# A change to a kernel

A Trainium2 kernel in Tile. Each change is traced through the code before it is run; then its result is given, and at the end why.

## The inputs

The reference program's inputs, by name, type and shape:

~~~text
x: float32 [64, 32, 256]
itok_B_1_198: int32 [64]
itok_B_0_7: int32 [64]
itok_B_0_6: int32 [64]
itok_B_0_15: int32 [64]
L0_cond_weights: float32 [200, 32, 32]
L0_attn_Wq: float32 [2048, 256]
L0_attn_Wk: float32 [2048, 256]
L0_attn_Wv: float32 [2048, 256]
L0_attn_Wg: float32 [2048, 256]
L0_attn_Wo: float32 [256, 2048]
L0_attn_Ws1: float32 [16, 256]
L0_attn_Ws2: float32 [1024, 16]
L0_attn_bs2: float32 [1024]
L0_attn_g_norm_weight: float32 [128]
L0_cond2_Wg: float32 [256, 1024]
L0_cond2_Wu: float32 [256, 1024]
L0_cond2_Wd: float32 [1024, 256]
L0_cond2_Ag: float32 [8, 256, 16]
L0_cond2_Bg: float32 [8, 16, 1024]
L0_cond2_Au: float32 [8, 256, 16]
L0_cond2_Bu: float32 [8, 16, 1024]
L0_cond2_Ad: float32 [8, 1024, 16]
L0_cond2_Bd: float32 [8, 16, 256]
L0_ffn_w1: float32 [682, 256]
L0_ffn_w3: float32 [682, 256]
L0_ffn_w2: float32 [256, 682]
L1_cond_W: float32 [256, 256]
L1_cond_A: float32 [8, 16, 256]
L1_cond_Bm: float32 [8, 256, 16]
L1_cond_scalings: float32 [8]
L1_attn_W_qkv: float32 [256, 768]
L1_attn_b_qkv: float32 [768]
L1_attn_W_dense: float32 [256, 256]
L1_attn_b_dense: float32 [256]
L1_cond2_W: float32 [16, 256, 256]
L1_cond2_b: float32 [16, 256]
L1_ffn_w_gate_up: float32 [1408, 256]
L1_ffn_w_down: float32 [256, 704]
~~~

## The kernel

This version passes the check below. Parts that the changes do not touch are left out, as marked.

~~~python
from contextlib import ExitStack
import numpy as np
import concourse.bass as bass
import concourse.tile as tile
from concourse import mybir
from concourse._compat import with_exitstack
F32 = mybir.dt.float32
I32 = mybir.dt.int32
AF = mybir.ActivationFunctionType
ALU = mybir.AluOpType
AX = mybir.AxisListType
P = 128
B = 64
T = 32
D = 256
NG = 16
ROUND = 12582912.0
_CONST = {}
_NCONST = 0
for _name, _n in (
    ("ident", 128), ("pair", 64), ("cos", 32), ("sin", 32), ("cos4", 4),
    ("sin4", 4), ("causal", 32), ("blk4", 4), ("blk8", 8), ("quad", 4), ("p_mod32", 1), ("p", 1), ("p_mod16", 1),
    ("row16", 1), ("head2", 2), ("out_row", 1),
):
    _CONST[_name] = (_NCONST, _NCONST + _n)
    _NCONST += _n
_IDX = {"cond_tok": (0, 16), "lora": (16, 80), "lora2": (80, 144), "expert": (144, 208), "expert_tok": (208, 224)}
_NIDX = 224
def _constants():
# ... lines 30 to 32 left out
    def put(name, a):
        lo, hi = _CONST[name]
        c[:, lo:hi] = np.asarray(a, f).reshape(P, hi - lo)
    same = p[:, None] // T == p[None, :] // T
    tri = (same & (p[:, None] <= p[None, :])).astype(f)
# ... lines 38 to 49 left out
    put("causal", np.where(np.arange(T)[None, :] > (p % T)[:, None], f(-1e30), f(0)))
    put("blk4", (p[:, None] // T == np.arange(4)[None, :]))
    put("blk8", (p[:, None] // 16 == np.arange(8)[None, :]))
    put("quad", (p[:, None] // 16 % 4 == np.arange(4)[None, :]))
# ... lines 54 to 56 left out
    put("out_row", p // 32 * 256 + p // 16 % 2 * 128 + p % 16)
    put("row16", p % 32 == 16)
    put("head2", (p[:, None] // 16 % 2 == np.arange(2)[None, :]))
    return c
@with_exitstack
def mk_kernel(
    ctx: ExitStack,
    tc: tile.TileContext,
    x_in, consts, idxs, condw, wqT, wkT, wvT, wgT, woT, ws1T, ws2T, gnw,
    cg, cu, cd, ag, bg, au, bu, ad, bd,
    f1T, f3T, f2T,
# ... lines 68 to 71 left out
):
    nc = tc.nc
    MULT, ADD, SUB, MAX, MIN = ALU.mult, ALU.add, ALU.subtract, ALU.max, ALU.min
    ctx.enter_context(tc.manual_schedule())
    keep = ctx.enter_context(tc.tile_pool(name="keep", bufs=1))
    psum = ctx.enter_context(tc.tile_pool(name="psum", bufs=8, space=bass.MemoryType.PSUM))
    def bank():
        return psum.tile([P, 512], F32, tag="ps", name="ps")
    ct = keep.tile([P, _NCONST], F32, tag="ct", name="ct")
    it = keep.tile([P, _NIDX], I32, tag="it", name="it")
    nc.sync.dma_start(out=it, in_=idxs)
    nc.sync.dma_start(out=ct, in_=consts)
    def const(name):
        lo, hi = _CONST[name]
        return ct[:, lo:hi]
    ident = const("ident")
    xq = [keep.tile([P, 2, D], F32, tag=f"x{q}", name=f"x{q}") for q in range(8)]
    def load_x(first, last):
        for q in range(first, last):
            nc.sync.dma_start(
                out=xq[q], in_=x_in[q * 256 : (q + 1) * 256, :].rearrange("(g p) f -> p g f", p=P)
            )
    load_x(0, 2)
    xg = [xq[g // 2][:, g % 2, :] for g in range(NG)]
    itf = keep.tile([P, _NIDX], F32, tag="itf", name="itf")
    def idx(name, of=itf):
        lo, hi = _IDX[name]
        return of[:, lo:hi]
    cidx = keep.tile([P, NG], I32, tag="cidx", name="cidx")
    nc.vector.tensor_copy(idx("cond_tok"), idx("cond_tok", it))
    nc.vector.tensor_scalar(cidx, idx("cond_tok"), 32.0, const("p_mod32"), MULT, ADD)
    scal = keep.tile([P, 1], F32, tag="scal", name="scal")
    gnwt = keep.tile([P, 1], F32, tag="gnwt", name="gnwt")
    ones = keep.tile([P, P], F32, tag="ones", name="ones")
    mhalf = keep.tile([P, 8], F32, tag="mhalf", name="mhalf")
    eidx = keep.tile([P, B], I32, tag="eidx", name="eidx")
    aidx = keep.tile([P, B], I32, tag="aidx", name="aidx")
    bidx = keep.tile([P, B], I32, tag="bidx", name="bidx")
    didx = keep.tile([P, NG], I32, tag="didx", name="didx")
    didf = keep.tile([P, NG], F32, tag="didf", name="didf")
    lidx = keep.tile([P, 8], I32, tag="lidx", name="lidx")
    lidf = keep.tile([P, 8], F32, tag="lidf", name="lidf")
    fold = keep.tile([P, P], F32, tag="fold", name="fold")
    def small_tables():
        rest = slice(_IDX["lora"][0], _NIDX)
        nc.vector.tensor_copy(itf[:, rest], it[:, rest])
        nc.vector.tensor_scalar(eidx, idx("expert"), 128.0, const("p"), MULT, ADD)
        nc.vector.tensor_scalar(aidx, idx("lora"), 128.0, const("p"), MULT, ADD)
        nc.vector.tensor_scalar(bidx, idx("lora"), 16.0, const("out_row"), MULT, ADD)
        folded = idx("expert")[:, :32]
        nc.vector.tensor_reduce(folded, ident.rearrange("p (r c) -> p c r", r=4), AX.X, ADD)
        nc.vector.tensor_copy(
            fold.rearrange("p (r c) -> p r c", r=4), folded.unsqueeze(1).to_broadcast([P, 4, 32])
        )
        own = idx("lora").rearrange("p (g b) -> p g b", b=4)
        of_group = keep.tile([P, NG, 4], F32, tag="m6", name="of_group")
        nc.vector.tensor_tensor(of_group, own, const("blk4").unsqueeze(1).to_broadcast([P, NG, 4]), MULT)
        nc.vector.tensor_reduce(didf, of_group, AX.X, ADD)
        nc.vector.tensor_scalar(didx, didf, 16.0, const("p_mod16"), MULT, ADD)
        nc.vector.tensor_scalar(idx("lora2", it), idx("lora2"), 128.0, const("p"), MULT, ADD)
        of_chunk = keep.tile([P, 8, 8], F32, tag="m6", name="of_chunk")
        nc.vector.tensor_tensor(
            of_chunk, idx("lora2").rearrange("p (c b) -> p c b", b=8),
            const("blk8").unsqueeze(1).to_broadcast([P, 8, 8]), MULT,
        )
        nc.vector.tensor_reduce(lidf, of_chunk, AX.X, ADD)
        nc.vector.tensor_scalar(lidx, lidf, 16.0, const("p_mod16"), MULT, ADD)
    slots = ctx.enter_context(tc.tile_pool(name="slots", bufs=10))
    def slot(name, shape):
        return slots.tile(shape, F32, tag="slot", name=name)
    kept = ctx.enter_context(tc.tile_pool(name="kept", bufs=1))
    f1 = kept.tile([P, 2, 768], F32, tag="f1", name="f1")
    f3 = kept.tile([P, 2, 768], F32, tag="f3", name="f3")
    f2w = kept.tile([P, 6, D], F32, tag="f2w", name="f2w")
    f13 = kept.tile([P, 2, P], F32, tag="f13", name="f13")
    guT = kept.tile([P, 2, 1408], F32, tag="guT", name="guT")
    dnT = kept.tile([P, 6, D], F32, tag="dnT", name="dnT")
    def largest(s, r, v):
        nc.vector.tensor_reduce(s, v, AX.X, MAX, apply_absolute_value=True)
        nc.vector.tensor_scalar(s, s, 1.0 / 127.0, 1e-8, MULT, MAX)
        nc.vector.reciprocal(r, s)
    def rounded(v, s, r):
        nc.vector.tensor_scalar(v, v, r, ROUND, MULT, ADD)
        nc.vector.tensor_scalar(v, v, ROUND, 127.0, SUB, MIN)
        nc.vector.tensor_scalar(v, v, -127.0, s, MAX, MULT)
    def prepare(pool):
        for t, src in ((f1, f1T), (f3, f3T), (f2w, f2T)):
            nc.scalar.dma_start(out=t, in_=src.rearrange("(c p) f -> p c f", p=P))
        nc.gpsimd.memset(dnT[:64, 5, :], 0.0)
        rows = [(wgu[k * P : (k + 1) * P, :], D) for k in range(11)]
        rows += [(wdown[k * P : (k + 1) * P, :], 704) for k in range(2)]
        tiles = {}
        def load_row(k):
            if k < len(rows):
                src, n = rows[k]
                t = pool.tile([P, n], F32, tag=f"row{n}", name=f"row{n}", bufs=2 if n == D else 1)
                nc.scalar.dma_start(out=t, in_=src)
                tiles[k] = t
        for t in (f1, f3, f2w):
            flat = t.rearrange("p c f -> p (c f)")
            part = pool.tile([P, 1], F32, tag="part", name="part")
# ... lines 173 to 177 left out
            s = pool.tile([P, 1], F32, tag="tsc", name="tsc")
            nc.vector.tensor_scalar(s, ps[:, :1], 1.0 / (682 * 256), None, MULT)
            r = pool.tile([P, 1], F32, tag="trc", name="trc")
# ... lines 181 to 192 left out
        for k, (_, n) in enumerate(rows):
            t = tiles.pop(k)
            s = pool.tile([P, 1], F32, tag="qs", name="qs")
            r = pool.tile([P, 1], F32, tag="qr", name="qr")
# ... lines 197 to 217 left out
            if k != 10:
                load_row(k + 2 if k < 10 else k + 1)
    def load(to, src):
        nc.sync.dma_start(out=to, in_=src)
        return to
# ... lines 223 to 245 left out
    dram = ctx.enter_context(tc.tile_pool(name="dram", bufs=1, space=bass.MemoryType.DRAM))
    alora = dram.tile([8 * P, 192], F32, tag="alora", name="alora")
    blora = dram.tile([8 * P, 2 * P], F32, tag="blora", name="blora")
    alin = dram.tile([8 * P, 32], F32, tag="alin", name="alin")
    blin = dram.tile([P, D], F32, tag="blin", name="blin")
    own_in = dram.tile([8 * P, D], F32, tag="own_in", name="own_in")
    own_out = dram.tile([8 * P, D], F32, tag="own_out", name="own_out")
    def tabulate():
        def ways_in(table, src, lo, rows):
            to = table.rearrange("(a p) v -> p a v", p=P)
            with nc.allow_non_contiguous_dma(reason="ranks of an adapter"):
                nc.sync.dma_start(
                    out=to[:, :, lo : lo + 16], in_=src[rows, :].rearrange("p (a i) -> p a i", i=16)
                )
        def every_other(k):
            return slice(k, D, 2)
# ... lines 262 to 264 left out
        def staged():
            return first.tile([P, D], F32, tag="sg", name="staged", bufs=2)
# ... lines 267 to 286 left out
        for i, src in enumerate((ag, au)):
# ... lines 288 to 302 left out
    first = ctx.enter_context(tc.tile_pool(name="first", bufs=1))
    chunks = [{} for _ in range(8)]
    def two(ap):
        return ap.rearrange("p (g f) -> p g f", g=2)
    def turned(of, name, pool, bufs=None, groups=(0, 1), to=None):
        ps = bank()
        for gi in groups:
            for c in range(2):
                nc.tensor.transpose(
                    ps[:, c * 256 + gi * P : c * 256 + (gi + 1) * P], of(gi, c), ident
                )
        t = pool.tile([P, 2, 256], F32, tag=name, name=name, bufs=bufs) if to is None else to
        cols = slice(groups[0] * P, (groups[-1] + 1) * P)
        nc.scalar.copy(t[:, :, cols], ps.rearrange("p (c t) -> p c t", c=2)[:, :, cols])
        return t
    def of_batch(m, ch):
        return m[:, ch * 8 : ch * 8 + 8].unsqueeze(2).to_broadcast([P, 8, T])
    def by_batch(ap):
        return ap.rearrange("p (b t) -> p b t", t=T)
    def tokens_in(ch):
        c = chunks[ch]
        third = ch % 3 == 2
        c["xT"] = turned(
            lambda gi, k: xq[ch][:, gi, :].rearrange("p (i two) -> p two i", two=2)[:, k, :],
            "xT3" if third else "xT", w if third else first, 1 if third else 2,
        )
    def tokens_back(ch):
        ps = bank()
        for gi in range(2):
            for k in range(2):
                nc.tensor.transpose(
                    ps[:, gi * 256 + k * P : gi * 256 + (k + 1) * P],
                    chunks[ch]["xT"][:, k, gi * P : (gi + 1) * P], ident,
                )
        nc.scalar.copy(
            xq[ch].rearrange("p g (i two) -> p g two i", two=2), ps.rearrange("p (g two i) -> p g two i", g=2, two=2)
        )
    def gather(to, table, at, held):
        if held:
            row = first.tile([P, 1], I32, tag="at", name="at", bufs=16)
            nc.vector.tensor_copy(row, at)
            at = row
        nc.gpsimd.indirect_dma_start(
            out=to, out_offset=None, in_=table, in_offset=bass.IndirectOffsetOnAxis(ap=at, axis=0)
        )
    def way_in(b):
        return mlp["ag", b // 4][:, b % 4 * 192 : (b % 4 + 1) * 192]
    def fetch_in(ch, b, held=True):
        gather(way_in(b), alora, aidx[:, ch * 8 + b : ch * 8 + b + 1], held)
    def way_out(b):
        return mlp["bx", b // 4][:, b % 4 * 256 : (b % 4 + 1) * 256]
    def fetch_out(ch, b, held=True):
        gather(way_out(b), blora, bidx[:, ch * 8 + b : ch * 8 + b + 1], held)
    def fetch_down(ch, gi, held=True):
        g = ch * 2 + gi
        gather(bdt[:, gi, :], bd, didx[:, g : g + 1], held)
    def fetch_linear(ch):
        rows = slice(ch * P, (ch + 1) * P)
        load(mlp["la"].rearrange("p j c i -> p (j c i)"), own_in[rows, :])
        load(mlp["lbt"], own_out[rows, :])
    def adapters_in(ch):
        c = chunks[ch]
        ps = bank()
        for gi in range(2):
# ... lines 367 to 374 left out
        c["u1"] = u1 = first.tile([P, 2, 4, T], F32, tag="sg", name="u1", bufs=2)
# ... lines 376 to 379 left out
    def adapters_spread(ch):
        c = chunks[ch]
        ps = bank()
# ... lines 383 to 385 left out
        u = first.tile([P, 2, 256], F32, tag="u", name="u")
# ... lines 387 to 391 left out
        c["hT"] = first.tile([P, 8, 256], F32, tag="hT", name="hT")
    def gate_up(ch, k):
        c = chunks[ch]
        part = slice(k % 4 * P, (k % 4 + 1) * P)
        ps = bank()
        c["gu", k] = ps
        for i, name in enumerate(("cgt", "cut")):
            for j in range(2):
                nc.tensor.matmul(
                    ps[:, i * 256 : (i + 1) * 256], lhsT=mlp[name, k // 4][:, j, part],
                    rhs=c["xT"][:, j, :], start=(i == 0 and j == 0), stop=False,
                )
    def gate_up_adapters(ch, g):
        c = chunks[ch]
        banks = [c.pop(("gu", 4 * g + r)) for r in range(4)]
# ... lines 407 to 415 left out
        for b, ps in enumerate(banks):
            sg = first.tile([P, 256], F32, tag="sg", name="sg", bufs=2)
            nc.scalar.activation(sg, ps[:, :256], AF.Silu)
            nc.vector.tensor_tensor(c["hT"][:, 4 * g + b, :], ps[:, 256:], sg, MULT)
    def down_adapters(ch):
        c = chunks[ch]
        ps = bank()
        for gi in range(2):
# ... lines 424 to 434 left out
    def down(ch):
        c = chunks[ch]
        ps = bank()
# ... lines 438 to 449 left out
        yT = big.tile([P, 2, 256], F32, tag="yT", name="yT")
        nc.scalar.copy(yT.rearrange("p c t -> p (c t)"), ps)
        c["yT"] = yT
        c["gT"] = first.tile([P, 8, 256], F32, tag="hT", name="gT")
        nc.gpsimd.memset(c["gT"][64:, 5, :], 0.0)
    def ffn_up(ch, k):
        c = chunks[ch]
        yT, gT = c["yT"], c["gT"]
        ps = bank()
        sg = first.tile([P, 256], F32, tag="sg", name="sg", bufs=2)
# ... lines 460 to 475 left out
    def ffn_down(ch):
        c = chunks[ch]
        ps = bank()
        for k in range(6):
            for i in range(2):
                nc.tensor.matmul(
                    ps[:, i * 256 : (i + 1) * 256], lhsT=f2w[:, k, i::2], rhs=c["gT"][:, k, :],
                    start=(k == 0 and i == 0), stop=(k == 5 and i == 1),
                )
        x = c["xT"].rearrange("p c t -> p (c t)")
        nc.vector.tensor_tensor(x, ps, x, ADD)
    def linear_adapters(ch):
        c = chunks[ch]
        ps = bank()
# ... lines 490 to 495 left out
        xa = big.tile([P, 2, 2, T], F32, tag="xa", name="xa")
        nc.vector.tensor_tensor(
            xa, ps[:, :64].rearrange("p (b t) -> p b t", b=2).unsqueeze(1).to_broadcast([P, 2, 2, T]),
            const("quad").rearrange("p (a b) -> p a b", a=2).unsqueeze(3).to_broadcast([P, 2, 2, T]), MULT,
        )
        c["xa"] = xa
    def linear(ch):
        c = chunks[ch]
        banks = [bank(), bank()]
        for gi in range(2):
# ... lines 506 to 511 left out
        for i in range(2):
            for gi in range(2):
                rows = slice(64 * gi, 64 * gi + 64)
                nc.tensor.matmul(
                    banks[gi][:, i * P : (i + 1) * P], lhsT=mlp["lbt"][rows, i * P : (i + 1) * P],
                    rhs=c["xa"][rows, :, :, :].rearrange("p a b t -> p (a b t)"), start=False, stop=(i == 1),
                )
        eT = big.tile([P, 2, 256], F32, tag="eT", name="eT", bufs=2)
        for gi in range(2):
            nc.scalar.copy(
                eT[:, :, gi * P : (gi + 1) * P], banks[gi][:, :256].rearrange("p (c t) -> p c t", c=2)
            )
        c["eT"] = eT
    with ExitStack() as s1:
        p1 = s1.enter_context(tc.tile_pool(name="p1", bufs=1))
        work = s1.enter_context(tc.tile_pool(name="work", bufs=2))
        preparing = prepare(s1.enter_context(tc.tile_pool(name="rows", bufs=2)))
        weights = {}
        def load_weights(hq, names=("wq", "wk", "wv", "wg", "wo")):
            got = weights.setdefault(hq, [])
            for name, src in (("wq", wqT), ("wk", wkT), ("wv", wvT), ("wg", wgT)):
                if name not in names:
                    continue
                t = slot(name, [P, 2, 512])
                cols = slice(hq * 512, (hq + 1) * 512)
                if name in ("wv", "wg"):
                    nc.sync.dma_start(out=t, in_=src[:, cols].rearrange("(c p) f -> p c f", p=P))
                else:
                    for c in range(2):
                        halves = src[c * P : (c + 1) * P, cols].rearrange(
                            "p (h half r) -> p half h r", h=4, half=2
                        )
                        for half in range(2):
                            nc.sync.dma_start(
                                out=t[:, c, half * 256 : (half + 1) * 256].rearrange(
                                    "p (h r) -> p h r", h=4
                                ),
                                in_=halves[:, half, :, :],
                            )
                got.append(t)
            if "wo" in names:
                t = slot("wo", [P, 4, D])
                nc.sync.dma_start(
                    out=t, in_=woT[hq * 512 : (hq + 1) * 512, :].rearrange("(h p) m -> p h m", p=P)
                )
                got.append(t)
        def scale_wo(hq):
            t = weights[hq][4]
            nc.vector.tensor_scalar(t, t, gnwt, None, MULT)
        ws1c = p1.tile([P, 2, 16], F32, tag="ws1c", name="ws1c")
        nc.sync.dma_start(out=ws1c, in_=ws1T.rearrange("(c p) r -> p c r", p=P))
        load_weights(0, ("wq", "wk"))
        ws2 = p1.tile([P, 1024], F32, tag="ws2", name="ws2")
        for i in range(4):
            nc.sync.dma_start(out=ws2[32 * i : 32 * i + 17, :], in_=ws2T)
        load_x(2, 4)
        load_weights(0, ("wv", "wg"))
        load_x(4, 8)
        nc.sync.dma_start(out=gnwt, in_=gnw)
        load_weights(0, ("wo",))
        nc.sync.dma_start(out=scal, in_=lscal)
        load_weights(1)
        ws1 = p1.tile([P, 2, 4, 32], F32, tag="ws1", name="ws1")
        nc.vector.memset(ws1, 0.0)
        cwt = p1.tile([P, NG, T], F32, tag="cwt", name="cwt")
        def gather_cond(q):
            for g in range(q * 4, q * 4 + 4):
                nc.gpsimd.indirect_dma_start(
                    out=cwt[:, g, :], out_offset=None, in_=condw,
                    in_offset=bass.IndirectOffsetOnAxis(ap=cidx[:, g : g + 1], axis=0),
                )
        hsT = [p1.tile([P, 2, 512], F32, tag=f"hsT{q}", name=f"hsT{q}") for q in range(4)]
        def condition(q):
            banks = [bank(), bank()]
            for gi in range(4):
                g = q * 4 + gi
                w4 = work.tile([P, 4, T], F32, tag="w4", name="w4")
                nc.vector.tensor_tensor(
                    w4,
                    cwt[:, g, :].unsqueeze(1).to_broadcast([P, 4, T]),
                    const("blk4").unsqueeze(2).to_broadcast([P, 4, T]),
                    MULT,
                )
                for c in range(2):
                    nc.tensor.matmul(
                        banks[c][:, gi * P : (gi + 1) * P],
                        lhsT=xg[g][:, c * P : (c + 1) * P],
                        rhs=w4.rearrange("p a b -> p (a b)"),
                        start=True, stop=True,
                    )
            for c in range(2):
                nc.scalar.copy(hsT[q][:, c, :], banks[c])
        rT = [p1.tile([P, 512], F32, tag=f"rT{q}", name=f"rT{q}") for q in range(4)]
        def low_rank(q):
            ps = bank()
            for c in range(2):
                nc.tensor.matmul(
                    ps, lhsT=ws1[:, c, :, :].rearrange("p i r -> p (i r)"), rhs=hsT[q][:, c, :],
                    start=(c == 0), stop=(c == 1),
                )
            nc.scalar.activation(rT[q], ps, AF.Identity, bias=const("row16"))
        gather_cond(0)
        gather_cond(1)
        nc.gpsimd.memset(mhalf, -0.5)
        nc.gpsimd.memset(ones, 1.0)
        condition(0)
        for i in range(4):
            nc.vector.tensor_copy(ws1[:, :, i, :16], ws1c)
        low_rank(0)
        cosb = const("cos").unsqueeze(1).to_broadcast([P, 16, T])
        sinb = const("sin").unsqueeze(1).to_broadcast([P, 16, T])
        steps = [(hq, q) for hq in range(4) for q in range(8)]
        state = [{} for _ in steps]
        def at(i):
            hq, q = steps[i]
            return hq, q, weights[hq], hsT[q // 2], (q % 2) * 256, state[i]
        def project_qk(i, which, pr):
            hq, q, w, hs, lo, s = at(i)
            wt = w[0 if which == "q" else 1]
            ps = bank()
            for half in range(2):
                for c in range(2):
                    nc.tensor.matmul(
                        ps[:, half * 256 : (half + 1) * 256],
                        lhsT=wt[:, c, half * 256 + pr * P : half * 256 + (pr + 1) * P],
                        rhs=hs[:, c, lo : lo + 256], start=(c == 0), stop=(c == 1),
                    )
            a = work.tile([P, 2, 256], F32, tag="ra", name="ra")
            b = work.tile([P, 2, 256], F32, tag="rb", name="rb")
            def by_t(ap):
                return ap.rearrange("p (b t) -> p b t", t=T)
            nc.vector.tensor_tensor(by_t(a.rearrange("p h t -> p (h t)")), by_t(ps), cosb, MULT)
            nc.vector.tensor_tensor(by_t(b.rearrange("p h t -> p (h t)")), by_t(ps), sinb, MULT)
            t = work.tile([P, 2, 256], F32, tag=f"{which}T", name=f"{which}T", bufs=2)
            nc.gpsimd.tensor_tensor(t[:, 0, :], a[:, 0, :], b[:, 1, :], SUB)
            nc.gpsimd.tensor_tensor(t[:, 1, :], a[:, 1, :], b[:, 0, :], ADD)
            s[which, pr] = t
        def by_parity(ap):
            return ap.rearrange("p (r e d) -> p r e d", r=2, e=2)
        def project_vg(i, which):
            hq, q, w, hs, lo, s = at(i)
            wt = w[2 if which == "v" else 3]
            for gi in range(2):
                ps = bank()
                for c in range(2):
                    nc.tensor.matmul(
                        ps, lhsT=hs[:, c, lo + gi * P : lo + (gi + 1) * P], rhs=wt[:, c, :],
                        start=(c == 0), stop=(c == 1),
                    )
                t = work.tile([P, 512], F32, tag=which, name=which, bufs=2)
                if which == "v":
                    nc.scalar.copy(t, ps)
                else:
                    to, of = by_parity(t), by_parity(ps)
                    nc.scalar.activation(to[:, :, 0, :], of[:, :, 0, :], AF.Silu)
                    for half in range(2):
                        here, there = slice(half * 64, half * 64 + 64), slice(64 - half * 64, P - half * 64)
                        nc.scalar.activation(to[here, :, 1, :], of[there, :, 1, :], AF.Silu)
                s[which, gi] = t
        E32 = float(np.exp(np.float32(32.0)))
        def slots_exp(i):
            hq, q, w, hs, lo, s = at(i)
            r = rT[q // 2]
            es = work.tile([P, 4, 256], F32, tag="es", name="es")
            banks = [bank() for _ in range(4)]
            for j in range(4):
                rows = slice(32 * j, 32 * j + 17)
                if j < 2:
                    l, m = r[rows, lo + j * P : lo + (j + 1) * P], ws2[rows, hq * 256 : (hq + 1) * 256]
                else:
                    c0 = hq * 256 + (j - 2) * P
                    l, m = ws2[rows, c0 : c0 + P], r[rows, lo : lo + 256]
                nc.tensor.matmul(banks[j][:, :256], lhsT=l, rhs=m, start=True, stop=True)
            for j in range(4):
                nc.scalar.activation(es[:, j, :], banks[j][:, :256], AF.Exp)
            s["es"] = es
        def slots_clip(i):
            flat = state[i]["es"].rearrange("p k m -> p (k m)")
            nc.vector.tensor_scalar(flat, flat, E32, 1.0 / E32, MIN, MAX)
        def quarters(product):
            for e in range(2):
                for at in range(2):
                    out = at ^ e
                    product(e, slice(64 * at, 64 * at + 64), slice(64 * out, 64 * out + 64))
        def cumsum(i):
            s = state[i]
            banks = [bank(), bank()]
            for gi in range(2):
                def product(e, rows, out):
                    nc.tensor.matmul(
                        banks[e][out, gi * P : (gi + 1) * P].rearrange("p (r m) -> p r m", r=2),
                        lhsT=const("pair")[rows, :],
                        rhs=by_parity(s["es"][:, gi, :])[rows, :, e, :], start=True, stop=True,
                    )
                quarters(product)
            t = work.tile([P, 2, 256], F32, tag="enz", name="enz")
# ... lines 708 to 710 left out
        def scores(i):
# ... lines 712 to 726 left out
            aT = work.tile([P, 2, 4, 64], F32, tag="aT", name="aT", bufs=1)
# ... lines 728 to 733 left out
        def attend(i):
# ... lines 735 to 738 left out
                def product(e, rows, out):
                    h = pr * 2 + e
                    nc.tensor.matmul(
                        banks[e][out, k * 64 : (k + 1) * 64], lhsT=s["aT"][rows, e, k, :],
                        rhs=s["es"][rows, gi, h * 64 : (h + 1) * 64], start=True, stop=True,
                    )
                quarters(product)
            ok = work.tile([P, 8, 64], F32, tag="ok", name="ok", bufs=1)
# ... lines 747 to 751 left out
            nmx = work.tile([P, 8], F32, tag="nmx", name="nmx")
            nc.vector.tensor_reduce(nmx, ok, AX.X, MAX, negate=True)
            qv = work.tile([P, 8, 64], F32, tag="qv", name="qv", bufs=1)
            rs = work.tile([P, 8], F32, tag="rs", name="rs")
# ... lines 756 to 761 left out
        def weigh(i):
            s = state[i]
            qe = work.tile([P, 512], F32, tag="qe", name="qe", bufs=1)
            nc.gpsimd.tensor_tensor(
                qe.rearrange("p (k e m) -> p e k m", k=4, e=2),
                s["qv"].rearrange("p (e k) m -> p e k m", e=2),
                s["enz"].rearrange("p e (k m) -> p e k m", k=4), MULT,
            )
            e2 = work.tile([P, 8], F32, tag="e2", name="e2")
            nc.vector.scalar_tensor_tensor(e2, s["rs"], 1e-5, s["rs"], MULT, MULT)
            s["qe"], s["e2"] = qe, e2
        def turn_qe(i):
            s = state[i]
            ps = bank()
            for k in range(4):
                nc.tensor.transpose(
                    ps[:, k * P : (k + 1) * P], s["qe"][:, k * P : (k + 1) * P], ident
                )
            t = work.tile([P, 4, P], F32, tag="qeT", name="qeT", bufs=1)
            nc.scalar.copy(t.rearrange("p k t -> p (k t)"), ps)
            s["qeT"] = t
        def mix(i):
# ... lines 784 to 797 left out
            w2T = work.tile([P, 2, 4, 64], F32, tag="w2T", name="w2T", bufs=1)
            for odd in range(2):
                nc.vector.tensor_tensor(
                    w2T[:, odd, :, :], banks[odd][:, :256].rearrange("p (k t) -> p k t", k=4),
                    const("pair").unsqueeze(1).to_broadcast([P, 4, 64]), MULT,
                )
            s["w2T"] = w2T
        def values(i):
            s = state[i]
            f = work.tile([P, 8], F32, tag="f", name="f")
# ... lines 808 to 812 left out
                def product(e, rows, out):
                    h = pr * 2 + e
                    nc.tensor.matmul(
                        po[e][out, k * P : (k + 1) * P], lhsT=s["w2T"][rows, e, k, :],
                        rhs=s["v", gi][rows, h * P : (h + 1) * P], start=True, stop=True,
                    )
                quarters(product)
            for e in range(2):
                for k in range(4):
                    sq = work.tile([P, P], F32, tag="sq", name="sq", bufs=1)
# ... lines 823 to 826 left out
        def norm(i):
            s = state[i]
            nc.vector.scalar_tensor_tensor(s["f"], s["f"], 1.0 / P, s["e2"], MULT, ADD)
            f2 = work.tile([P, 8], F32, tag="f2", name="f2")
            nc.gpsimd.tensor_tensor(f2, s["f"], mhalf, ALU.pow)
            s["f2"] = f2
        def gate(i):
            s = state[i]
            f2 = s["f2"]
            for gi in range(2):
                s["og", gi] = work.tile([P, 4, P], F32, tag="og", name="og")
            for k in range(4):
                for e in range(2):
                    gi, h = k // 2, k % 2 * 2 + e
                    nc.vector.scalar_tensor_tensor(
                        s["og", gi][:, h, :], s["po"][e][:, k * P : (k + 1) * P],
                        f2[:, e * 4 + k : e * 4 + k + 1], s["g", gi][:, h * P : (h + 1) * P], MULT, MULT,
                    )
        def turn_og(i):
            s = state[i]
            for gi in range(2):
# ... lines 848 to 850 left out
                t = work.tile([P, 4, P], F32, tag="ogT", name="ogT")
                to = t.rearrange("p (r e) t -> p r e t", e=2)
                of = ps.rearrange("p (r e t) -> p r e t", r=2, e=2)
                nc.scalar.copy(to[:, :, 0, :], of[:, :, 0, :])
                for half in range(2):
                    here, there = slice(half * 64, half * 64 + 64), slice(64 - half * 64, P - half * 64)
                    nc.scalar.copy(to[:, :, 1, here], of[:, :, 1, there])
                s["ogT", gi] = t
        def leave(i):
            hq, q, w, hs, lo, s = at(i)
            ps = bank()
            for gi in range(2):
                for h in range(4):
                    nc.tensor.matmul(
                        ps[:, gi * D : (gi + 1) * D], lhsT=s["ogT", gi][:, h, :], rhs=w[4][:, h, :],
                        start=(h == 0), stop=(h == 3),
                    )
            xf = xq[q].rearrange("p g f -> p (g f)")
            nc.vector.tensor_tensor(xf, ps, xf, ADD)
            s.clear()
        def turn(n):
            def on(i, f, *a):
                if 0 <= i < len(steps):
                    f(i, *a)
            def more(*at):
                if n in at:
                    next(beyond)
            def ahead():
                if 2 <= n < len(steps):
                    next(preparing, None)
            N = len(steps)
            on(n + 1, slots_exp)
# ... lines 883 to 888 left out
            more(N - 1)
            on(n + 1, project_qk, "q", 0)
            on(n + 1, project_qk, "k", 0)
            if n < 2:
                condition(n + 2)
            on(n - 1, values)
            on(n, attend)
# ... lines 896 to 901 left out
            on(n, weigh)
            on(n, project_vg, "v")
            on(n, project_vg, "g")
            if n < 2:
                low_rank(n + 2)
            if n < 1:
                gather_cond(n + 3)
            if n == 1:
                small_tables()
            ahead()
            more(N - 1)
            on(n, turn_qe)
            on(n - 1, turn_og)
# ... lines 915 to 934 left out
        for n in range(-1, len(steps) + 2):
# ... lines 936 to 947 left out
            if n >= 3:
                next(tabulating, None)
            if n in (8, 16):
                load_weights(n // 8 + 1)
            if n % 8 == 0 and n < 32:
                scale_wo(n // 8)
        for _ in preparing:
            pass
    w = ctx.enter_context(tc.tile_pool(name="w", bufs=1))
    big = ctx.enter_context(tc.tile_pool(name="big", bufs=1))
    work = ctx.enter_context(tc.tile_pool(name="work2", bufs=2))
    def load_w(name, shape, src):
        return load(w.tile(shape, F32, tag=name, name=name), src)
    bdt = w.tile([P, 2, D], F32, tag="bdt", name="bdt")
    for gi in range(2):
        fetch_down(0, gi, False)
    fetch_linear(0)
    ud = w.tile([P, 2, 4, T], F32, tag="ud", name="ud")
    nc.gpsimd.memset(ud.rearrange("p g b t -> p (g b t)"), 0.0)
    lw = load_w("lw", [P, 2, D], lwT.rearrange("(p c) f -> p c f", c=2))
    wqk = w.tile([P, 2, 4, 2, 2, 32], F32, tag="wqk", name="wqk")
    bqk = w.tile([P, 2, 2, 32], F32, tag="bqk", name="bqk")
    with nc.allow_non_contiguous_dma(reason="sixteen columns of a head"):
        for o in range(2):
            for which in range(2):
                for c in range(2):
                    for i in range(4):
                        load(
                            wqk[:, c, i, o, which, :].rearrange("p (h d) -> p h d", h=2),
                            wqkv[c * P : (c + 1) * P, :].rearrange(
                                "p (o i h s d) -> p o i s h d", o=2, i=4, h=2, s=3
                            )[:, o, i, which, :, :],
                        )
                for i in range(4):
                    load(
                        bqk[32 * i : 32 * i + 32, o, which, :].rearrange("p (h d) -> p h d", h=2),
                        bqkv.rearrange("(o i h s d) -> o i s h d", o=2, i=4, h=2, s=3)[
                            o, i, which, :, :
                        ].partition_broadcast(32),
                    )
        wv = w.tile([P, 2, 16, 16], F32, tag="wv2", name="wv2")
# ... lines 989 to 993 left out
    vt = w.tile([P, 2, 16, 16], F32, tag="vt", name="vt")
    def queries_keys(ch):
        c = chunks[ch]
        qk = work.tile([P, 2, 4, 128], F32, tag="qk", name="qk", bufs=1)
        for gi in range(2):
# ... lines 999 to 1012 left out
        ra = work.tile([P, 64, 4], F32, tag="ra4", name="ra4", bufs=1)
        rb = work.tile([P, 64, 4], F32, tag="rb4", name="rb4", bufs=1)
        flat = qk.rearrange("p g b f -> p (g b f)")
        v = flat.rearrange("p (x d) -> p x d", d=16)
        def freq(name, lo, n):
            return const(name)[:, lo : lo + n].unsqueeze(1).to_broadcast([P, 64, n])
        nc.vector.tensor_tensor(ra, v[:, :, 0:4], freq("cos4", 0, 4), MULT)
# ... lines 1020 to 1022 left out
        qkT = work.tile([P, 16, 2, T], F32, tag="qkT", name="qkT", bufs=1)
        nc.vector.transpose(qkT.rearrange("p k s t -> p (k s t)"), flat)
        kb = work.tile([P, 16, 2, T], F32, tag="kb", name="kb", bufs=1)
# ... lines 1026 to 1030 left out
        ps = bank()
        for gi in range(2):
# ... lines 1033 to 1041 left out
    def attn_scores(ch, k):
# ... lines 1043 to 1045 left out
        banks = c["banks"]
# ... lines 1047 to 1057 left out
        s = work.tile([P, 2, 16, T], F32, tag="sc", name="sc", bufs=1)
# ... lines 1059 to 1065 left out
        mx = work.tile([P, 32], F32, tag="mx2", name="mx2")
# ... lines 1067 to 1069 left out
    def attn_exp(ch):
        c = chunks[ch]
        flat = c["s"].rearrange("p h j -> p (h j)")
        nc.scalar.activation(flat, flat, AF.Exp, scale=0.25)
    def attn_weights(ch):
        c = chunks[ch]
        rs = work.tile([P, 32], F32, tag="rs2", name="rs2")
        nc.vector.tensor_reduce(rs, c["s"], AX.X, ADD)
        nc.vector.reciprocal(rs, rs)
        nc.vector.tensor_tensor(c["s"], c["s"], rs.unsqueeze(2).to_broadcast([P, 32, T]), MULT)
        pT = work.tile([P, 32, T], F32, tag="pT", name="pT", bufs=1)
        nc.vector.transpose(pT.rearrange("p h t -> p (h t)"), c["s"].rearrange("p h j -> p (h j)"))
        c["pT"] = pT
    def attn_values(ch, heads=4):
        c = chunks[ch]
        banks = [bank() for _ in range(4)]
        tiles = 8 // heads
        for gi in range(2):
# ... lines 1088 to 1100 left out
        aoT = work.tile([P, 4, 4, T], F32, tag="aoT", name="aoT", bufs=1)
        own = const("quad") if heads == 4 else const("head2")
# ... lines 1103 to 1112 left out
        ps = bank()
# ... lines 1114 to 1124 left out
    def fetch(ch, b):
        got = experts.setdefault(ch, {})
        if b < 8:
            at, table = eidx[:, ch * 8 + b : ch * 8 + b + 1], ew
            t = work.tile([P, 2, D], F32, tag="we", name="we", bufs=8)
            to = t.rearrange("p c f -> p (c f)")
            got[b] = t
        else:
            at, table = idx("expert_tok", it)[:, ch * 2 + b - 8 : ch * 2 + b - 7], eb
            if b == 8:
                got[8] = work.tile([P, 2, D], F32, tag="eb", name="eb", bufs=1)
            to = got[8][:, b - 8, :]
        gather(to, table, at, True)
    def run_experts(ch, groups=(0, 1)):
        c = chunks[ch]
        got = experts[ch]
        bias = got[8]
        ps = bank()
        for gi in groups:
# ... lines 1144 to 1150 left out
        if groups[0] == 0:
            c["y"] = work.tile([P, 2, D], F32, tag="y", name="y", bufs=1)
            c["y3T"] = work.tile([P, 2, 256], F32, tag="y3T", name="y3T", bufs=1)
# ... lines 1154 to 1157 left out
        s = work.tile([P, 2], F32, tag="ys", name="ys")
        r = work.tile([P, 2], F32, tag="yr", name="yr")
        largest(s[:, :n], r[:, :n], y[:, g, :] if n > 1 else y[:, groups[0], :])
        for i, gi in enumerate(groups):
            rounded(y[:, gi, :], s[:, i : i + 1], r[:, i : i + 1])
    def turn_y(ch, groups=(0, 1)):
        c = chunks[ch]
        turned(lambda gi, k: c["y"][:, gi, k * P : (k + 1) * P], "", None, None, groups, c["y3T"])
    def quant_up(ch, gi):
        c = chunks[ch]
        h = work.tile([P, 704], F32, tag="h", name="h")
        for n in range(2):
# ... lines 1170 to 1178 left out
            sg = work.tile([P, 352], F32, tag="sg2", name="sg2")
# ... lines 1180 to 1182 left out
    def quant_h(ch, gi):
        h = chunks[ch]["h", gi]
        s = work.tile([P, 1], F32, tag="hs", name="hs")
        r = work.tile([P, 1], F32, tag="hr", name="hr")
        largest(s, r, h)
        rounded(h, s, r)
    def turn_h(ch, gi):
        c = chunks[ch]
        if gi == 0:
            c["h3T"] = work.tile([P, 2, 6, P], F32, tag="h3T", name="h3T", bufs=1)
        h, h3T = c["h", gi], c["h3T"]
        ps, last = bank(), bank()
        for k in range(4):
            nc.tensor.transpose(ps[:, k * P : (k + 1) * P], h[:, k * P : (k + 1) * P], ident)
        for k, lo in ((0, 512), (1, 576)):
            nc.tensor.transpose(last[:, k * P : (k + 1) * P], h[:, lo : lo + P], ident)
        nc.scalar.copy(h3T[:, gi, 0:4, :], ps.rearrange("p (k t) -> p k t", k=4))
        nc.scalar.copy(h3T[:, gi, 4:6, :], last[:, :256].rearrange("p (k t) -> p k t", k=2))
    def quant_down(ch, gi):
        c = chunks[ch]
        apart = ch >= 5
        if gi == 0:
            c["res"] = work.tile([P, 2, D], F32, tag="res", name="res", bufs=1)
        if gi == 0 or apart:
            c["last"] = bank()
        ps, res = c["last"], c["res"]
# ... lines 1209 to 1222 left out
        def on(i, f, *a):
            if 0 <= i < 8:
                f(i, *a)
        last = n == 7
        begun = n == 0
        def gu(*ks):
            for k in ks:
                if not begun:
                    on(n, gate_up, k)
# ... lines 1232 to 1352 left out
        for gi in range(2):
# ... lines 1354 to 1357 left out
def kernel(**inputs):
# ... lines 1359 to 1361 left out
    def per_token(i):
        return np.repeat(i.reshape(NG, 4).T, T, axis=0)
    def to_all(i):
        return np.broadcast_to(i[None, :], (P, i.shape[0]))
    idxs = np.concatenate(
        [
            per_token(a["itok_B_1_198"]), to_all(a["itok_B_0_7"]), to_all(a["itok_B_0_6"]),
            to_all(a["itok_B_0_15"]), per_token(a["itok_B_0_15"]),
        ],
        axis=1,
    )
    def ranks(m):
        return m.transpose(1, 0, 2).reshape(m.shape[1], -1)
    def padded(m, axis):
        pad = [(0, 0), (0, 0)]
        pad[axis] = (0, 768 - m.shape[axis])
        return np.pad(m, pad)
# ... lines 1379 to 1418 left out
    for name, v in arrays.items():
        v = np.ascontiguousarray(v)
        sent[f"in_{name}"] = v
        args.append(
            nc.dram_tensor(f"in_{name}", v.shape, mybir.dt.from_np(v.dtype), kind="ExternalInput").ap()
        )
    args.append(nc.dram_tensor("out_0", (B * T, D), F32, kind="ExternalOutput").ap())
# ... lines 1426 to 1430 left out
~~~

## The check

Each version is built for the chip and then run in the instruction-level simulator with its race detector on. The run must end, and the outputs must be finite and agree with the reference within bounds. A version can fail by a data race, a semaphore race, a deadlock, NaN or inf, wrong values, a read of memory that it has not written, or a refusal by the build. The simulator fills memory that was never written with NaN and refuses most reads of bytes that still belong to an earlier tile. Tile gives a tile its slot at its first write; tiles of one tag take their slots in the order in which the code first writes them, while other ready work may be reordered; a deadlock over slots is found when the kernel is built.

## Change 1, to the kernel above

~~~diff
--- before.py
+++ after.py
@@ -79,8 +79,8 @@
         return psum.tile([P, 512], F32, tag="ps", name="ps")
     ct = keep.tile([P, _NCONST], F32, tag="ct", name="ct")
     it = keep.tile([P, _NIDX], I32, tag="it", name="it")
-    nc.sync.dma_start(out=it, in_=idxs)
-    nc.sync.dma_start(out=ct, in_=consts)
+    nc.sync.dma_start(out=it[:, :16], in_=idxs[:, :16])
+    nc.scalar.dma_start(out=ct, in_=consts)
     def const(name):
         lo, hi = _CONST[name]
         return ct[:, lo:hi]
@@ -559,14 +559,27 @@
             t = weights[hq][4]
             nc.vector.tensor_scalar(t, t, gnwt, None, MULT)
         ws1c = p1.tile([P, 2, 16], F32, tag="ws1c", name="ws1c")
-        nc.sync.dma_start(out=ws1c, in_=ws1T.rearrange("(c p) r -> p c r", p=P))
-        load_weights(0, ("wq", "wk"))
+        nc.scalar.dma_start(out=ws1c, in_=ws1T.rearrange("(c p) r -> p c r", p=P))
+        plain = []
+        for name, src, queue in (("wq", wqT, nc.sync), ("wk", wkT, nc.scalar)):
+            t, to = slot(f"{name}p", [P, 2, 512]), slot(name, [P, 2, 512])
+            queue.dma_start(out=t, in_=src[:, :512].rearrange("(c p) f -> p c f", p=P))
+            plain.append((t, to))
+            weights.setdefault(0, []).append(to)
+        def halves_first(which, copy):
+            t, to = plain[which]
+            for c in range(2):
+                copy(
+                    to[:, c, :].rearrange("p (half h r) -> p half h r", half=2, h=4),
+                    t[:, c, :].rearrange("p (h half r) -> p half h r", h=4, half=2),
+                )
         ws2 = p1.tile([P, 1024], F32, tag="ws2", name="ws2")
         for i in range(4):
             nc.sync.dma_start(out=ws2[32 * i : 32 * i + 17, :], in_=ws2T)
-        load_x(2, 4)
+        load_x(2, 6)
         load_weights(0, ("wv", "wg"))
-        load_x(4, 8)
+        load_x(6, 8)
+        nc.sync.dma_start(out=it[:, 16:], in_=idxs[:, 16:])
         nc.sync.dma_start(out=gnwt, in_=gnw)
         load_weights(0, ("wo",))
         nc.sync.dma_start(out=scal, in_=lscal)
@@ -581,43 +594,50 @@
                     in_offset=bass.IndirectOffsetOnAxis(ap=cidx[:, g : g + 1], axis=0),
                 )
         hsT = [p1.tile([P, 2, 512], F32, tag=f"hsT{q}", name=f"hsT{q}") for q in range(4)]
-        def condition(q):
+        own = first.tile([P, NG, 4, T], F32, tag="hT", name="own")
+        def own_weights(lo, hi):
+            shape = [P, hi - lo, 4, T]
+            nc.vector.tensor_tensor(
+                own[:, lo:hi, :, :], cwt[:, lo:hi, :].unsqueeze(2).to_broadcast(shape),
+                const("blk4").unsqueeze(1).unsqueeze(3).to_broadcast(shape), MULT,
+            )
+        def condition(q, halves=(0, 1)):
             banks = [bank(), bank()]
-            for gi in range(4):
+            for gi in range(halves[0] * 2, halves[-1] * 2 + 2):
                 g = q * 4 + gi
-                w4 = work.tile([P, 4, T], F32, tag="w4", name="w4")
-                nc.vector.tensor_tensor(
-                    w4,
-                    cwt[:, g, :].unsqueeze(1).to_broadcast([P, 4, T]),
-                    const("blk4").unsqueeze(2).to_broadcast([P, 4, T]),
-                    MULT,
-                )
                 for c in range(2):
                     nc.tensor.matmul(
                         banks[c][:, gi * P : (gi + 1) * P],
                         lhsT=xg[g][:, c * P : (c + 1) * P],
-                        rhs=w4.rearrange("p a b -> p (a b)"),
+                        rhs=own[:, g, :, :].rearrange("p a b -> p (a b)"),
                         start=True, stop=True,
                     )
+            cols = slice(halves[0] * 256, halves[-1] * 256 + 256)
             for c in range(2):
-                nc.scalar.copy(hsT[q][:, c, :], banks[c])
+                nc.scalar.copy(hsT[q][:, c, cols], banks[c][:, cols])
         rT = [p1.tile([P, 512], F32, tag=f"rT{q}", name=f"rT{q}") for q in range(4)]
-        def low_rank(q):
+        def low_rank(q, halves=(0, 1)):
+            cols = slice(halves[0] * 256, halves[-1] * 256 + 256)
             ps = bank()
             for c in range(2):
                 nc.tensor.matmul(
-                    ps, lhsT=ws1[:, c, :, :].rearrange("p i r -> p (i r)"), rhs=hsT[q][:, c, :],
+                    ps[:, cols], lhsT=ws1[:, c, :, :].rearrange("p i r -> p (i r)"), rhs=hsT[q][:, c, cols],
                     start=(c == 0), stop=(c == 1),
                 )
-            nc.scalar.activation(rT[q], ps, AF.Identity, bias=const("row16"))
-        gather_cond(0)
-        gather_cond(1)
+            nc.scalar.activation(rT[q][:, cols], ps[:, cols], AF.Identity, bias=const("row16"))
+        for q in range(4):
+            gather_cond(q)
         nc.gpsimd.memset(mhalf, -0.5)
         nc.gpsimd.memset(ones, 1.0)
-        condition(0)
         for i in range(4):
             nc.vector.tensor_copy(ws1[:, :, i, :16], ws1c)
-        low_rank(0)
+        own_weights(0, 1)
+        own_weights(1, 2)
+        halves_first(0, nc.scalar.copy)
+        condition(0, (0,))
+        low_rank(0, (0,))
+        halves_first(1, nc.vector.tensor_copy)
+        own_weights(2, 4)
         cosb = const("cos").unsqueeze(1).to_broadcast([P, 16, T])
         sinb = const("sin").unsqueeze(1).to_broadcast([P, 16, T])
         steps = [(hq, q) for hq in range(4) for q in range(8)]
@@ -889,6 +909,9 @@
             more(N - 1)
             on(n + 1, project_qk, "q", 0)
             on(n + 1, project_qk, "k", 0)
+            if n == -1:
+                condition(0, (1,))
+                own_weights(4, 8)
             if n < 2:
                 condition(n + 2)
             on(n - 1, values)
@@ -902,12 +925,14 @@
             on(n, weigh)
             on(n, project_vg, "v")
             on(n, project_vg, "g")
+            if n == -1:
+                low_rank(0, (1,))
+                own_weights(8, 16)
             if n < 2:
                 low_rank(n + 2)
-            if n < 1:
-                gather_cond(n + 3)
             if n == 1:
                 small_tables()
+                next(preparing)
             ahead()
             more(N - 1)
             on(n, turn_qe)
~~~

### Trace

1. The diff in order.
   - Preamble: `it[:, :16]` loads on sync, `ct` on the scalar queue.
   - Weights of head group 0: `ws1c` moves to the scalar queue. `load_weights(0, ("wq", "wk"))` becomes four `slot(...)` tiles: `wqp`, `wq`, `wkp`, `wk`. Two are loaded by DMA and two are to be filled by `halves_first`. Tag "slot", `bufs=10`.
   - Loads: `load_x(2, 6)` and `load_x(6, 8)`; `it[:, 16:]` loads later.
   - Conditioning: `own` in pool `first`, tag "hT", replaces `w4`. `condition` and `low_rank` take halves. All four `gather_cond` run early. `halves_first` is called twice.
   - `turn`: second halves at n == -1, `own_weights(4, 8)` and `(8, 16)`, `gather_cond(n + 3)` removed, `next(preparing)` at n == 1.

2. Split index load. `_IDX["cond_tok"]` is (0, 16), so `nc.vector.tensor_copy(idx("cond_tok"), idx("cond_tok", it))` reads exactly the 16 loaded columns. Columns 16 to 224 arrive by `nc.sync.dma_start(out=it[:, 16:], ...)`. The first printed reader is `small_tables()` at n == 1, through `it[:, rest]`, with `rest` from 16. The write comes before it in program order and Tile tracks the dependency. No unwritten byte is read here.

3. Two queues for `ct` and `it`. `cidx` needs `const("p_mod32")` from `ct` and also `it`. Two queues may complete in any order, and the Trainium skill's DMA page says only a completion semaphore orders such loads. Tile generates a wait on each producer, so `cidx` waits for both.

4. The slot pool before the change. `slots` has `bufs=10` with one tag. `load_weights(0, ...)` made wq, wk, wv, wg, wo and `load_weights(1)` made five more: 5 + 5 = 10. The next request, `load_weights(n // 8 + 1)` at n == 8, comes when group 0 is being finished. The ten slots were exactly full during the first phase.

5. The slot pool after the change, by first write in code order. A slot belongs to a tile from its first write, so the `slot(...)` calls for `wq` and `wk` take nothing yet.
   - 1: `wqp`, by `queue.dma_start(out=t, ...)` on sync.
   - 2: `wkp`, by the same line on scalar.
   - 3, 4: wv and wg of group 0, from `load_weights(0, ("wv", "wg"))`.
   - 5: wo of group 0, from `load_weights(0, ("wo",))`.
   - 6 to 10: wq, wk, wv, wg, wo of group 1, from `load_weights(1)`, which the diff leaves in place right after the `scal` load.
   - 11: `wq` of group 0, by `halves_first(0, nc.scalar.copy)`.
   - 12: `wk` of group 0, by `halves_first(1, nc.vector.tensor_copy)`.
   Ten are taken before the eleventh is asked for.

6. Can any of the ten be free when number 11 is first written?
   - `wqp`: its readers are the two copies in `halves_first(0, ...)`, `copy(to[:, c, :]..., t[:, c, :]...)`. These are the same instructions whose output is `wq`. The release of `wqp` follows its last reader, the c = 1 copy, while `wq` needs its slot at c = 0.
   - `wkp`: read only in `halves_first(1, ...)`, whose output is tile 12, first written after tile 11.
   - wv and wg of group 0: read in `project_vg` for steps 0 to 7, which comes after `halves_first` in the code.
   - wo of group 0: scaled by `scale_wo(0)` at n == 0 and read by `leave` through step 7.
   - All five of group 1: read from step 8 on.
   No slot is released before the c = 0 copy.

7. Could the scheduler avoid this by first writing `wq` ahead of `load_weights(1)`? Tiles of one tag are first written in the order in which the code writes them. The code writes `wo` of group 1 before `wq` of group 0, so the eleventh place is fixed. No other printed work can release one of the ten: under `tc.manual_schedule()` each engine issues in written order, and the matmuls that read the weight tiles, those of `project_vg` among them, stand on the tensor engine at or behind `project_qk(0, "q", 0)`, which reads `weights[0][0]`, the unwritten `wq`. The cycle is: the copy into `wq` waits for a slot; the earliest release, of `wqp`, waits for that copy.

8. Does the order of `tile()` calls help? The calls run `wqp`, `wq`, `wkp`, `wk`, which would put `wq` second if calls allocated. They do not; the first write does. The finding of step 7 stands.

9. Copy shapes in `halves_first`. `to[:, c, :]` is 512 = half 2 × h 4 × r 64, and `t[:, c, :]` is split as (h half r) and permuted to half h r. This is the arrangement that the removed DMA halves produced. Both copies are SBUF to SBUF on engines that may write there, so the operands are legal.

10. The tile `own`. [P, 16, 4, 32] is 2048 floats, and "hT" elsewhere is `[P, 8, 256]`, also 2048, so the pool does not grow. The last printed use of `own` is `condition(3)` at n == 1. Printed writers of other "hT" tiles belong to the chunk functions, reached near the end of the step loop or behind it. Lines of `turn` and `chunk_0` are left out, so an earlier user cannot be excluded, but nothing printed shows one. `own_weights` covers 0..1, 1..2, 2..4, 4..8 and 8..16, that is all 16 groups, each ahead of its reader: `condition(0, (1,))` reads groups 2 and 3, `condition(1)` groups 4 to 7 after `own_weights(4, 8)`, `condition(2)` groups 8 to 11 at n == 0 after `own_weights(8, 16)`.

11. Halves of step 0. At n == -1, `slots_exp` for step 0 has `lo = 0` and reads `rT[0]` columns 0 to 255. `project_qk` and `project_vg` read `hsT[0]` columns 0 to 255. Those were produced by `condition(0, (0,))` and `low_rank(0, (0,))`. Columns 256 to 511 belong to step 1, first read at n == 0, after `condition(0, (1,))` and `low_rank(0, (1,))`. In `condition`, only the written columns of the banks are copied out, and each output is one `start=True, stop=True` matmul, so no partial sum is cleared by a neighbour's start.

12. `next(preparing)` at n == 1 needs `ident`, `ones` and `fold` at most, as far as printed. `small_tables()` on the line before writes `fold`, and `memset(ones, 1.0)` is earlier. Much of `prepare` is left out and is not judged.

13. Weighing. Indices, halves and `own` close on printed lines. The slot count does not: 12 tiles of tag "slot" are live together against 10, and the eleventh is filled from a tile that can only be released by that same filling. It holds on every schedule and is found when the kernel is built, before any value could be wrong. The forecast is a deadlock over slots at the first `nc.scalar.copy` of `halves_first(0, ...)`.

Verdict before the run: it deadlocks (chance of passing: 4 in 100).

### Result

The version deadlocked.

~~~text
DeadlockException: Deadlock detected!
Tile wq_128 (needed by I-237, InstTensorCopy from kernel.py::572) is waiting for a slot of tag 'slot' of pool 'slots' (bufs=10); all of that tag's slots are held by wg_144, wg_165, wk_158, wkp_130, wo_150, wo_167, wq_153, wqp_127, wv_142, wv_163.
If the tiles on a line above must be live at the same time, raise bufs= for their tag or give some of them another tag.
  line 1451, in kernel: with tile.TileContext(nc) as tc:
~~~

## Trying a fix

Steps 5 to 7 found this fault. The message's `wq_128` is the eleventh tile of tag `slot` against `bufs=10`. Among its holders, `wq_153`, `wk_158`, `wv_163`, `wg_165` and `wo_167` come from `load_weights(1)`, which must follow both `halves_first` calls.

~~~diff
--- before.py
+++ after.py
@@ -584,5 +584,4 @@
         load_weights(0, ("wo",))
         nc.sync.dma_start(out=scal, in_=lscal)
-        load_weights(1)
         ws1 = p1.tile([P, 2, 4, 32], F32, tag="ws1", name="ws1")
         nc.vector.memset(ws1, 0.0)
@@ -639,4 +638,5 @@
         halves_first(1, nc.vector.tensor_copy)
         own_weights(2, 4)
+        load_weights(1)
         cosb = const("cos").unsqueeze(1).to_broadcast([P, 16, T])
         sinb = const("sin").unsqueeze(1).to_broadcast([P, 16, T])
~~~

Group 0 and its two plain copies take seven slots. Group 1 fills three more, and its last two reuse those of `wqp` and `wkp`, whose readers all stand earlier. Ten tiles then hold the ten slots, as in the passing kernel, until group 0's last readers free slots for `load_weights(2)`. No space is added. The remaining risk is a fault that the build failure hid, such as `own` sharing tag `hT` or the earlier `next(preparing)` meeting left-out lines. Chance of passing: 87 in 100.

The patched version passed the check.

The run confirms that moving `load_weights(1)` behind the copies ends the deadlock and that nothing hidden fails the check; the patched version was not run on a chip. The patch cures the fault and keeps the staged loads. It gives up the earlier place of all five group 1 loads. As one undivided call, `load_weights(1)` has to follow both `halves_first` calls. If it were split, four of its loads could stay ahead, and only the fifth, `wo` in the order of the code, would have to come later.

## Why change 1 failed

The deciding rule is in the check's statement: a tile takes its slot at its first write, and tiles of one tag are first written in code order. Before the change, head groups 0 and 1 took five slots each by plain loads, which fitted `bufs=10` exactly. No load needed a staging tile in the same tag, so no first write had to wait for a release before step 0 could run.

On a chip. The build stops while the instructions are being ordered, so no program exists and nothing reaches a chip.

The trace in hindsight. The cause was reached in steps 5 to 7. Step 13 errs in "12 tiles of tag "slot" are live together": twelve are requested in all, but in code order `wqp` is done before `wk` is first written, so eleven is the most needed at once. Eleven against ten still deadlocks. Step 12 rests on left-out lines of `prepare`, and step 10 partly on left-out lines of `turn` and `chunk_0`. The failing build reaches neither, but the patched version keeps `own`, the halves and `next(preparing)` and passes, so those doubts are settled for the check.

To carry over. When a direct load becomes a staging tile plus a later copy in the same slot tag, list first writes in code order against `bufs`, and check that each staging tile's last reader does not wait on a first write that finds all `bufs` slots taken by tiles of which none can be released before that write.
